# A change to a kernel

A Trainium2 kernel in raw Bass. Each change is traced through the code before it is run; then its result is given, and at the end why.

## The inputs

From the reference program:

~~~python
kernel_name = 'mk_conv_preact_d2_conv_nchw256_r2_e0f8a0'
~~~

The reference program's inputs, by name, type and shape:

~~~text
x: float32 [4, 128, 32, 32]
L0_conv_w_off: float32 [27, 128, 3, 3]
L0_conv_b_off: float32 [27]
L0_conv_weight: float32 [128, 128, 3, 3]
L0_conv_bias: float32 [128]
L0_conv_gamma: float32 [128]
L0_conv_beta: float32 [128]
L1_conv_w1: float32 [128, 128, 3, 3]
L1_conv_gamma1: float32 [128]
L1_conv_beta1: float32 [128]
L1_conv_w2: float32 [128, 128, 3, 3]
L1_conv_gamma2: float32 [128]
L1_conv_beta2: float32 [128]
~~~

## The kernel

This version passes the check below. Parts that the changes do not touch are left out, as marked.

~~~python
from contextlib import ExitStack
import concourse.bass as bass
from concourse import mybir
F32 = mybir.dt.float32
F32R = mybir.dt.float32r
I32 = mybir.dt.int32
ALU = mybir.AluOpType
ACT = mybir.ActivationFunctionType
AX = mybir.AxisListType
B, C, H, W = 4, 128, 32, 32
P = 128
K = 3
TAPS = K * K
HW = H * W
OFFC = 3 * TAPS
GRP = 32
EPS = 1e-5
BIG = 512
FOLDS = 4
REACH = 2
WR, WC = 6, 19
KW = WR * WC
HALF = W // 2
COL0 = (0, W - WC)
PAIRS = (H + K - 1) // 2
CH = (PAIRS + 1) // 2
CHUNKS = B * CH
HAT = TAPS * (WR + WC)
HATS = 4
PATCHES = 4
STACK = 3 * GRP
VSLOTS = 18
WROWS = 8
WGRPS = H // WROWS
SPECULATED = 3
RING = 2
ROWS = H + 2
PW = W + 2
TR = P // W
NT = HW // P
TILES = B * NT
def build(nc, x, w_off, b_off, wd, bias, gamma, beta, w1, g1, be1, w2, g2, be2, out):
# ... lines 43 to 45 left out
    xt = nc.dram_tensor("xt", ((B * (H + K) + K) * W, 2 * P), F32).ap()
    xt_rows = xt.rearrange("(r w) c -> r w c", w=W)
    with ExitStack() as ctx:
        def sb(name, shape, dt=F32, of=None):
            return (of or ctx).enter_context(nc.sbuf_tensor(name, shape, dt))
        def sem(name):
            return ctx.enter_context(nc.semaphore(name))
# ... lines 53 to 70 left out
        zpad = sb("zpad", [K * W, 2 * P])
        ident = sb("ident", [P, P])
        g32 = sb("g32", [P, P])
        g16 = sb("g16", [P, P])
        ones = sb("ones", [P, P])
# ... lines 76 to 121 left out
        PS = ctx.enter_context(nc.psum_tensor("PS", [P, 2 * B, BIG], F32))
        OFF_PS = [PS[0:STACK, 4 + m, :] for m in range(4)]
        OM_PS = [PS[:, 4 + m, 0:4 * STACK].rearrange("p (j y c) -> p j y c", j=4, y=K) for m in range(4)]
        T_PS = [PS[:, 2 * m:2 * m + 2, :].rearrange("p a (k c) -> p (a k) c", c=P) for m in range(2)]
        S_PAIR = [PS[0:KW, u, :].rearrange("p (t n) -> p t n", n=P // 2) for u in range(2)]
        S_LAST = PS[0:KW, 2, 0:P]
        WD_PS = [PS[:, m, 0:K * P] for m in (6, 2, 3)]
        V_PS = [PS[:, 3 + 2 * u:5 + 2 * u, 0:2 * TAPS * HALF] for u in range(2)]
        O_PS = PS[:, 7, 0:WROWS * W]
        Q_PS = PS[:, 2, P:P + K * P]
        FZ_PS = [PS[:, m, 0:P] for m in range(2)]
        FO_PS = [PS[:, 2 + m, 0:P] for m in range(2)]
# ... lines 134 to 139 left out
        gn_in, gn_mean, gn_dev, gn_msq, gn_var, gn_std, gn_ok = (
            sem(n) for n in ("gn_in", "gn_mean", "gn_dev", "gn_msq", "gn_var", "gn_std", "gn_ok"))
# ... lines 142 to 166 left out
        POOL_CHUNKS = 3
        ACT_STORES = (4, 6)
        v_bias, v_gamma, v_beta, v_g1, v_be1, v_g2, v_be2 = (vec[:, i:i + 1] for i in range(7))
        def order(n, b):
            return {GN0: min(b, 2), GN8: 3 + 2 * b, GN1: 4 + 2 * b, BN1: 3 + 2 * B, BN2: 4 + 2 * B}[n]
        IN_LOOP = [(n, b) for b in range(B - 1) for n in (GN8, GN1) if (n, b) != (GN1, B - 2)]
        def images(n, b):
            return slice(b, B if n == GN0 and b == 2 else b + 1)
        def group_sums(n, b):
            at = images(n, b)
            if n == GN0:
                return PS[:, 7, at], PS[:, 7, B + at.start:B + at.stop]
            bank, col = (2, P) if (n, b) in IN_LOOP else (7, 0)
            col += 4 * (2 * b + (n == GN1))
            return PS[:, bank, col:col + 1], PS[:, bank, col + 2:col + 3]
        def scale_of(n, b):
            return nsm[:, n, 8, b:b + 1]
        def shift_of(n, b):
            return nsm[:, n, 9, b:b + 1]
        def inner(img, b):
            r = b % RING * ROWS + 1
            return img[:, r:r + H, 1:1 + W]
        def plain(b):
            return xb[:, b, :]
        def chunk(m, n):
            return m[:, n // 2, (n % 2) * BIG:(n % 2 + 1) * BIG]
        def ychunk(n):
            return plain(n // 2)[:, (n % 2) * BIG:(n % 2 + 1) * BIG]
        def chunk_rows(img, n):
            r = n // 2 % RING * ROWS + 1 + (n % 2) * (H // 2)
            return img[:, r:r + H // 2, 1:1 + W]
        def square(a):
            return a.rearrange("p (h w) -> p h w", w=W)
        def pixels(b):
            r = (K + b * (H + K)) * W
            return xt[r:r + HW, :].rearrange("(k p) c -> p k c", p=P)
        def pairs(n):
            return 1 if n % CH == CH - 1 else 2
        def pair_no(n, u):
            return n // CH * PAIRS + 2 * (n % CH) + u
        def pairs_through(n):
            return pair_no(n, pairs(n) - 1) + 1
        def patches_through(n):
            return sum(16 * 2 * pairs(m) for m in range(n % PATCHES, n + 1, PATCHES))
        def taps_at(n, u):
            s = 4 * (n % CH) + 2 * u
            return (K, TAPS) if s == 0 else (0, 2 * K) if s == H else (0, TAPS)
        def by_pair(m, n):
            return m[:, n % 2, :].rearrange("k (u t p) -> k u t p", u=2, t=TAPS)
        def first_taps(n):
            return min(TAPS - 1, taps_at(n, pairs(n) - 1)[1])
        def om_at(n, ch):
            at = (n % CH) * GRP + ch + 2 * K
            m = omr[:, n // CH, :, :, :].rearrange("p y j c -> p (y j c)")[:, at:at + K * (CH * GRP - K)]
            return m.rearrange("p (y c) -> p y c", y=K)[:, :, 0:K]
        def hat_rows(n):
            return hat[:, n % HATS, 0:TAPS * WR]
        def hat_cols(n):
            return hat[:, n % HATS, TAPS * WR:HAT]
# ... lines 226 to 240 left out
        TAP_ORDER = [[K + 1] + [k for k in range(TAPS) if k != K + 1], [k for k in range(TAPS) if k != K + 1] + [K + 1]]
        def tap_rows(h, k):
            return (1 if (h, k // K) == (0, 0) else 0), H // 2 - (1 if (h, k // K) == (1, K - 1) else 0)
        def tap_out(m, h, k):
            r0, r1 = tap_rows(h, k)
            return square(m)[:, r0:r1, :]
        def tap_in(img, b, h, k):
            r0, r1 = tap_rows(h, k)
            r = b % RING * ROWS + h * (H // 2) + k // K
            return img[:, r + r0:r + r1, k % K:k % K + W]
        PIECES = ((8, 7), (6, 5, 4), (3, 2), (1, 0))
        def piece_at(n, place):
            m = 2 * n + place - 5
            b, r = m // (2 * CH), m % (2 * CH)
            return (b, r // 4, r % 4) if 0 <= b < B and r < 4 * WGRPS else None
        def ends_in(n):
            p = piece_at(n, 0)
            return p[0:2] if p and p[2] == len(PIECES) - 1 else None
        PIECES_SPECULATED = sum(piece_at(n, place) is not None for n in range(SPECULATED) for place in range(2))
        assert PIECES_SPECULATED == 1
        TERN = SPECULATED
        TURNS = [TERN + m for m in (11, 12, 13, 14, 15, 20)]
        woff_sum = PS[:, 0, 0:TAPS * OFFC].rearrange("p (y x o) -> p x y o", y=K, x=K)
        def woff_part(lo):
            return woffT[:, lo, :, :].rearrange("p x (y g) -> p x y g", y=K)[:, :, :, 0:OFFC]
        block = ctx.enter_context(nc.Block())
        @block.sync
        def _(sp):
            for h in range(2):
                sp.dma_start(chunk(xs, h), chunk(x_v, h)).then_inc(x_half[h], 16)
            for b in range(1, B):
                sp.dma_start(xs[:, b, :], x_v[:, b, :]).then_inc(x_in[b], 16)
            sp.dma_start(wraw[0][:, :], w1.rearrange(flat)).then_inc(w1_in, 16)
            sp.dma_start(wraw[1][:, :], w2.rearrange(flat)).then_inc(w2_in, 16)
            for i, v in enumerate((bias, gamma, beta, g1, be1, g2, be2)):
                sp.dma_start(vec[:, i:i + 1], v.rearrange("(c a) -> c a", a=1)).then_inc(vec_in, 16)
            sp.wait_ge(pads, 11)
            for b in range(B + 1):
                r = b * (H + K) * W
                sp.dma_start(xt[r:r + K * W, :], zpad[:, :]).then_inc(zpad_out, 16)
            def store_pixels(b):
                sp.wait_ge(xtlo_ok, b + 1)
                sp.dma_start(pixels(b), xtt[:, b % 2, :, :, :].rearrange("p k a c -> p k (a c)").bitcast(F32)).then_inc(xt_out[b], 16)
            def replicate(b):
                sp.wait_ge(mask_ok, b + 1)
                for ky in range(1, K):
                    for src, dst, j in ((0, ky * GRP, 0), (P - ky * GRP, 0, 1)):
                        n = P - ky * GRP if j == 0 else ky * GRP
                        sp.dma_start(omr[dst:dst + n, b, K - 1 - ky, j:j + H // 4, :],
                                     omr[src:src + n, b, K - 1, 0:H // 4, :]).then_inc(rep_in[b], 16)
            def fetch_patches(n):
                b = n // CH
                if n % CH == 0:
                    sp.wait_ge(xt_out[b], 16)
                if n >= PATCHES:
                    sp.wait_ge(v_mm, pairs_through(n - PATCHES))
                    sp.wait_ge(patch_in[n % PATCHES], patches_through(n - PATCHES))
                for m in range(2 * pairs(n)):
                    r, c = b * (H + K) + 4 * (n % CH) + 2 * (m // 2), COL0[m % 2]
                    sp.dma_start(patch[:, n % PATCHES, m, :, :].rearrange("p a c -> p (a c)").bitcast(F32),
                                 xt_rows[r:r + WR, c:c + WC, :]).then_inc(patch_in[n % PATCHES], 16)
            store_pixels(0)
            replicate(0)
            sp.wait_ge(zpad_out, 16 * (B + 1))
            store_pixels(1)
            fetch_patches(0)
            fetch_patches(1)
            store_pixels(2)
            replicate(1)
            fetch_patches(2)
            store_pixels(3)
            fetch_patches(3)
            for n in range(PATCHES, CHUNKS):
                fetch_patches(n)
                if n - PATCHES in (0, 1):
                    replicate(2 + n - PATCHES)
            for n in range(CHUNKS - PATCHES, CHUNKS):
                sp.wait_ge(patch_in[n % PATCHES], patches_through(n))
            for n in range(2 * B):
                if n not in ACT_STORES:
                    sp.wait_ge(out_ok[n], 1)
                    sp.dma_start(chunk(out_v, n), ychunk(n)).then_inc(out_done, 16)
            sp.wait_ge(out_done, 16 * 2 * B)
        @block.gpsimd
        def _(pool):
            g = nc.gpsimd
            g.memset(ident[:, :], 1.0).then_inc(gps, 1)
            g.memset(g32[:, :], 0.25).then_inc(gps, 1)
            g.memset(g16[:, :], 0.125).then_inc(gps, 1)
            g.iota(ci[:, 0:1], [[0, 1]], base=0, channel_multiplier=1).then_inc(tabs, 1)
            g.iota(coli[:, :], [[-1, K], [1, WC]], base=1, channel_multiplier=0).then_inc(tabs, 1)
            g.iota(rowi[:, :], [[1, WR]], base=-2, channel_multiplier=0).then_inc(tabs, 1)
            pool.wait_ge(gps, 3)
            g.affine_select(out=ident[:, :], in_=ident[:, :], compare_op=ALU.is_equal, fill=0.0, base=0,
                            pattern=[[-1, P]], channel_multiplier=1).then_inc(consts, 1)
            for m, n in ((g32, 4), (g16, 8)):
                v = m[:, :].rearrange("p (g n) -> p g n", n=n)
                g.affine_select(out=v, in_=v, compare_op=ALU.is_ge, fill=0.0, base=0,
                                pattern=[[-n, P // n], [0, n]], channel_multiplier=1).then_inc(gps, 1)
            pool.wait_ge(gps, 5)
            for m, n in ((g32, 4), (g16, 8)):
                v = m[:, :].rearrange("p (g n) -> p g n", n=n)
                g.affine_select(out=v, in_=v, compare_op=ALU.is_ge, fill=0.0, base=n - 1,
                                pattern=[[n, P // n], [0, n]], channel_multiplier=-1).then_inc(consts, 1)
            for img in (xhi, xlo):
                m = img[:, :, :].bitcast(F32)
                by_image = m.rearrange("p (b r) w -> p b r w", b=RING)
                for border in (by_image[:, :, 0, :], by_image[:, :, ROWS - 1, :], by_image[:, :, 1:ROWS - 1, 0:PW:PW - 1]):
                    g.memset(border, 0.0).then_inc(pads, 1)
            for border in (omr[:, :, :, 0:CH:CH - 1, :].rearrange("p b y j c -> p (b y) j c"), omc[:, :, 0:W],
                           omc[:, :, (H + 1) * W:ROWS * W], omr[:, :, K - 1, 1:CH - 1, OFFC:GRP], zpad[:, :]):
                g.memset(border, 0.0).then_inc(pads, 1)
            g.memset(ones[:, :], 1.0).then_inc(consts, 1)
            g.iota(bxi[:, :], [[0, K], [1, K]], base=-1, channel_multiplier=0).then_inc(consts, 1)
            g.iota(colw[:, :], [[1, W]], base=0, channel_multiplier=0).then_inc(consts, 1)
            g.iota(byi[:, :], [[TR, NT], [1, K], [0, K], [1, TR]], base=-1, channel_multiplier=0).then_inc(consts, 1)
            def fold_weights(i, level):
                n = C * TAPS >> level + 1
                if level == 0:
                    pool.wait_ge((w1_in, w2_in)[i], 16)
                else:
                    pool.wait_ge(tern_fold, FOLDS * i + level)
                src = fold[i] if level else wraw[i]
                g.tensor_tensor(fold[i][:, 0:n], src[:, 0:n], src[:, n:2 * n], ALU.add).then_inc(tern_fold, 1)
            def low_parts(b):
                pool.wait_ge(xn_ok, 1) if b == 0 else pool.wait_ge(xn_late, b - 1)
                pool.wait_ge(xhi_ok, b + 1)
                g.tensor_tensor(inner(xlo, b), square(plain(b)), inner(xhi, b), ALU.subtract).then_inc(xlo_pool, 1)
            low_parts(0)
            low_parts(2)
            def distances(n):
                if n == 0:
                    pool.wait_ge(tab_ok, 2)
                if n % CH == 0:
                    pool.wait_ge(rep_in[n // CH], 64)
                if n >= HATS:
                    pool.wait_ge(vt_ok, n - HATS + 1)
                g.tensor_tensor(hat_rows(n).rearrange("p (y x r) -> p y x r", y=K, x=K),
                                om_at(n, 0).unsqueeze(3).to_broadcast([P, K, K, WR]),
                                rtab[:, :].unsqueeze(1).unsqueeze(1).to_broadcast([P, K, K, WR]), ALU.subtract).then_inc(hat_d, 1)
                g.tensor_tensor(hat_cols(n).rearrange("p (y x j) -> p y x j", y=K, x=K),
                                om_at(n, TAPS).unsqueeze(3).to_broadcast([P, K, K, WC]),
                                ctab[:, :, :].unsqueeze(1).to_broadcast([P, K, K, WC]), ALU.subtract).then_inc(hat_d, 1)
            def outer(n):
                pool.wait_ge(hat_d, 2 * n + 2)
                pool.wait_ge(hat_ok, n + 1)
                if n >= 2:
                    pool.wait_ge(vt_ok, n - 1)
                g.tensor_tensor(rowm[:, n % 2, :, :].rearrange("p (y x) r -> p y x r", y=K),
                                hat_rows(n).rearrange("p (y x r) -> p y x r", y=K, x=K),
                                om_at(n, 2 * TAPS).unsqueeze(3).to_broadcast([P, K, K, WR]), ALU.mult).then_inc(rowm_ok, 1)
                pool.wait_ge(rowm_ok, n + 1)
                if n >= 2:
                    pool.wait_ge(s_mm, 3 * (n - 1))
                g.tensor_tensor(vt[:, n % 2, :, :].rearrange("p t (r j) -> p t r j", r=WR),
                                rowm[:, n % 2, :, :].unsqueeze(3).to_broadcast([P, TAPS, WR, WC]),
                                hat_cols(n).rearrange("p (t j) -> p t j", t=TAPS).unsqueeze(2)
                                .to_broadcast([P, TAPS, WR, WC]), ALU.mult).then_inc(vt_ok, 1)
            def add_y(b, h):
                pool.wait_ge(y_norm, b + 1)
                g.tensor_tensor(chunk(xs, 2 * b + h), chunk(xs, 2 * b + h), ychunk(2 * b + h), ALU.add).then_inc(x1_ok, 1)
            for n in range(-5, CHUNKS):
                if 0 <= n + 3 < CHUNKS:
                    outer(n + 3)
                if n + 5 < CHUNKS:
                    distances(n + 5)
                if n == -4:
                    for level in range(FOLDS):
                        fold_weights(0, level)
                if 0 <= n < FOLDS:
                    fold_weights(1, n)
                if n >= CH and n % CH in (7, 8):
                    add_y(n // CH - 1, n % CH - 7)
            for n in range(POOL_CHUNKS):
                pool.wait_ge(f_relu, n + 1)
                g.tensor_tensor(ychunk(n), ychunk(n), chunk(xs, n), ALU.add).then_inc(out_ok[n], 1)
        @block.tensor
        def _(pe):
            t = nc.tensor
            pe.wait_ge(consts, 3)
            pe.wait_ge(woff_in, 16)
            v = woff_raw[:, :].rearrange("o (c k) -> o k c", k=TAPS)
            for k in range(TAPS):
                last = t.transpose(PS[:, 0, k * OFFC:(k + 1) * OFFC], v[:, k, :], ident[0:OFFC, 0:OFFC])
            last.then_inc(woff_t, 1)
            def turn_deformable(m):
                if m == 0:
                    pe.wait_ge(wd_in, 16)
                v = wd_raw[:, :].rearrange("o (c k) -> o k c", k=TAPS)
                for k in range(K * m, K * m + K):
                    last = t.transpose(WD_PS[m][:, (k % K) * P:(k % K + 1) * P], v[:, k, :], ident[:, :])
                last.then_inc(wd_t, 1)
            def group_mean(n, b):
                pe.wait_ge(gn_in, order(n, b) + 1)
                t.matmul(group_sums(n, b)[0], (g16 if n == GN8 else g32)[:, :], mv[:, n, images(n, b), 0],
                         start=True, stop=True).then_inc(gn_mean, 1)
            def group_square(n, b):
                pe.wait_ge(gn_dev, order(n, b) + 1)
                t.matmul(group_sums(n, b)[1], (g16 if n == GN8 else g32)[:, :], nsm[:, n, 1, images(n, b)],
                         start=True, stop=True).then_inc(gn_msq, 1)
            group_mean(GN0, 0)
            group_square(GN0, 0)
            for m in range(K):
                turn_deformable(m)
            def turn_image(b):
                if b < 2:
                    pe.wait_ge(xn_ok, b + 1)
                else:
                    pe.wait_ge(xn_late, b - 1)
                    pe.wait_ge(xtlo_ok, b - 1)
                if b == 1:
                    pe.wait_ge(wd_ok, K)
                for k in range(NT):
                    last = t.transpose(T_PS[b % 2][:, k, :], plain(b)[:, k * P:(k + 1) * P], ident[:, :])
                last.then_inc(xt_mm, 1)
            def offset_part(b, h, part):
                if (b, h, part) == (0, 0, 0):
                    pe.wait_ge(xhi_top, 1)
                elif not part:
                    pe.wait_ge(xhi_ok, b + 1)
                elif b in (0, 2):
                    pe.wait_ge(xlo_pool, b // 2 + 1)
                else:
                    pe.wait_ge(xlo_ok, b // 2 + 1)
                if (b, h) == (1, 0):
                    pe.wait_ge(wd_ok, 1)
                if (b, h) == (1, 1):
                    pe.wait_ge(gn_var, order(GN0, 2) + 1)
                if b >= 2:
                    pe.wait_ge(off_sum, 2 * b + h - 3)
                r = b % RING * ROWS + 1 + h * (H // 2)
                for kx, lo in PASSES[part]:
                    last = t.matmul(OFF_PS[(2 * b + h) % 4], woffT[:, lo, kx, :], (xhi, xlo)[part][:, r:r + H // 2, kx:kx + W],
                                    start=(part, lo, kx) == (0, 0, 0), stop=(part, kx) == (1, K - 1))
                    for sums, n, at in SUMS.get((b, h, part), ()):
                        if (kx, lo) == at:
                            sums(GN0, n)
                if part:
                    last.then_inc(off_mm, 1)
            PASSES = [[(kx, lo) for lo in range(2) for kx in range(K)], [(kx, 0) for kx in range(K)]]
            def turn_offsets(b):
                if b == 0:
                    pe.wait_ge(pads, 11)
                pe.wait_ge(off_tail, 2 * b + 2)
                for step in range(K):
                    if step:
                        pe.wait_ge(off_t, 2 * (K * b + step))
                    for j in range(4):
                        for half in range(2):
                            ky = (step + half) % K
                            at = slice(ky * GRP, ky * GRP + GRP)
                            r = 4 * (4 * half + j) + ky
                            ins = t.transpose(OM_PS[(2 * b + half) % 4][:, j, ky, :], omc[at, b % 2, r * W:r * W + P], ident[at, at])
                            if j == 3:
                                ins.then_inc(off_t, 1)
            SUMS = {(0, 0, 0): ((group_mean, 1, (2, 0)), (group_square, 1, (1, 1))),
                    (1, 0, 0): ((group_mean, 2, (0, 0)), (group_square, 2, (2, 1)))}
            def offset_conv(b, h):
                for part in range(2):
                    offset_part(b, h, part)
            pe.wait_ge(woff_ok, 1)
            pe.wait_ge(pads, 6)
            for part in range(2):
                for h in range(2):
                    offset_part(0, h, part)
            turn_image(0)
            offset_part(1, 0, 0)
            turn_offsets(0)
            offset_part(1, 0, 1)
            turn_image(1)
            offset_conv(1, 1)
            turn_image(2)
            offset_conv(2, 0)
            turn_offsets(1)
            turn_image(3)
            offset_conv(2, 1)
            offset_conv(3, 0)
            def turn_pairs_out(n):
                pe.wait_ge(vt_ok, n + 1)
                if n:
                    pe.wait_ge(slo_ok, 3 * n - 1)
                else:
                    pe.wait_ge(xtlo_ok, B)
                for tap in range(first_taps(n)):
                    for u in range(pairs(n)):
                        at = slice(u * P // 2, (u + 1) * P // 2)
                        ins = t.transpose(S_PAIR[u][:, tap, :], vt[at, n % 2, tap, :], ident[at, at])
                        if tap == first_taps(n) - 1:
                            ins.then_inc(s_mm, 1 if pairs(n) == 2 else 3)
            def turn_last_out(n):
                if pairs(n) == 2:
                    if n:
                        pe.wait_ge(slo_ok, 3 * n)
                    t.transpose(S_LAST, vt[:, n % 2, TAPS - 1, :], ident[:, :]).then_inc(s_mm, 1)
            def sample(n, u):
                if u >= pairs(n):
                    return
                pe.wait_ge(slo_ok, 3 * n + 3)
                pe.wait_ge(patch_in[n % PATCHES], patches_through(n))
                before = [p for p in range(n) if pairs(p) > u]
                if before:
                    pe.wait_ge(vlo_ok, pair_no(before[-1], u) + 1)
                elif n == 0:
                    pe.wait_ge(off_sum, 2 * B - 2 + 2 * u)
                hi, lo = (by_pair(m, n)[:, u, :, :].rearrange("k t (q w) -> k q t w", q=2) for m in (shi, slo))
                t0, t1 = taps_at(n, u)
                for e in range(2):
                    m = 2 * u + e
                    at = (slice(None), slice(None), slice(t0, t1), slice(e * HALF, (e + 1) * HALF))
                    v = V_PS[u][:, e, :].rearrange("c (q t w) -> c q t w", q=2, t=TAPS)[:, :, t0:t1, :]
                    t.matmul(v, patch[:, n % PATCHES, m, 0, :], hi[at], start=True, stop=False)
                    t.matmul(v, patch[:, n % PATCHES, m, 0, :], lo[at], start=False, stop=False)
                    last = t.matmul(v, patch[:, n % PATCHES, m, 1, :], hi[at], start=False, stop=True)
                last.then_inc(v_mm, 1)
            def combine(b, k, piece):
                if piece == 0:
                    pe.wait_ge(vlo_ok, pair_no(CH * b + 2 * k + 1, 1) + 1)
                    if (b, k) != (0, 0):
                        pe.wait_ge(y_ok, WGRPS * b + k)
                if piece == 1:
                    pe.wait_ge(vlo_ok, pair_no(CH * b + 2 * k + 2, 0) + 1)
                for tap in PIECES[piece]:
                    ky, kx = K - 1 - tap // K, tap % K
                    s = (WROWS * k + ky) % 16
                    hi, lo = (m[:, s:s + WROWS, tap, :] for m in (vhi, vlo))
                    w = K * ky + kx
                    t.matmul(O_PS, wdhi[:, w, :], hi, start=(tap == TAPS - 1), stop=False)
                    t.matmul(O_PS, wdhi[:, w, :], lo, start=False, stop=False)
                    last = t.matmul(O_PS, wdlo[:, w, :], hi, start=False, stop=(tap == 0))
                last.then_inc(o_mm, 1)
            def far_turn():
                pe.wait_ge(far_in, 1)
                t.transpose(PS[0:1, 2, P:2 * P], far[:, B:B + 1], ident[:, :]).then_inc(far_t, 1)
            def tern_sums(step):
                if step == 0:
                    pe.wait_ge(tern_in, 1)
                    t.transpose(Q_PS[0:6, 0:P], tw[:, 0:6], ident[:, :]).then_inc(tern_tr, 1)
                else:
                    pe.wait_ge(tern_rd, 1)
                    t.matmul(Q_PS[:, P:P + 12], ones[0:6, :], tw[0:6, 8:20], start=True, stop=True).then_inc(tern_bc, 1)
            def turn_ternary(i):
                pe.wait_ge(tern_ok, i // K + 1)
                if i:
                    pe.wait_ge(q_ok, i)
                v = wraw[i // K][:, :].rearrange("o (c k) -> o k c", k=TAPS)
                for k in range(K):
                    last = t.transpose(Q_PS[:, k * P:(k + 1) * P], v[:, i % K * K + k, :], ident[:, :])
                last.then_inc(q_t, 1)
            def beside(n):
                if n == 1:
                    far_turn()
                    return far_ok, 1
                if n == TERN + 5:
                    tern_sums(0)
                    return tern_rd, 1
                if n == TERN + 6:
                    tern_sums(1)
                    return tern_th, 1
                if n in TURNS:
                    turn_ternary(TURNS.index(n))
                    return q_ok, TURNS.index(n) + 1
                for b in range(B - 1):
                    for m, first in ((GN8, CH * (b + 1) + 3), (GN1, CH * (b + 2) + 1)):
                        if (m, b) in IN_LOOP and n == first:
                            group_mean(m, b)
                            return gn_dev, order(m, b) + 1
                        if (m, b) in IN_LOOP and n == first + 1:
                            group_square(m, b)
                            return gn_var, order(m, b) + 1
                return None
            def slot(n):
                if n >= 0:
                    sample(n, 0)
                if n == 0:
                    turn_offsets(B - 1)
                    turn_pairs_out(n + 2)
                    turn_last_out(n + 2)
                if piece_at(n, 0):
                    combine(*piece_at(n, 0))
                if n >= 0:
                    sample(n, 1)
                used = None
                if n > 0 and n + 1 < CHUNKS:
                    pe.wait_ge(slo_ok, 3 * n + 6)
                    used = beside(n)
                if n and n + 2 < CHUNKS:
                    turn_pairs_out(n + 2)
                if piece_at(n, 1):
                    combine(*piece_at(n, 1))
                if n and n + 2 < CHUNKS:
                    if used:
                        pe.wait_ge(*used)
                    turn_last_out(n + 2)
            def conv_part(q, b, h, part, done):
                src, ready = ((xhi, xhi_ok), (xlo, xlo_ok))[part] if done is c1_mm else ((xhi, r1hi_ok), (xlo, r1lo_ok))[part]
                pe.wait_ge(ready, (B, 2)[part] + b + 1 if done is c1_mm else 2 * b + h + 1 + (h == 0))
                for i, k in enumerate(TAP_ORDER[part]):
                    last = t.matmul(tap_out(PS[:, 2 * b + h, :], h, k), q[:, k, :], tap_in(src, b, h, k),
                                    start=(i == 0 and part == 0), stop=(i == TAPS - 1 and part == 1))
                if part:
                    last.then_inc(done, 1)
            def convolutions():
                between = {(0, 0): [(group_mean, GN1, B - 2)],
# ... lines 644 to 674 left out
            with pe.Else():
                t.matmul(O_PS, wdhi[:, 0, :], vhi[:, 0:WROWS, TAPS - 1, :], start=False, stop=True).then_inc(o_mm, 1)
                pe.wait_ge(shi_ok, 3 * (SPECULATED + 2))
                pe.wait_ge(vt_ok, SPECULATED + 4)
# ... lines 679 to 682 left out
                for b in range(B):
                    with pe.Fori(0, TAPS) as k:
                        it = b * TAPS + k
                        for j in range(NT):
# ... lines 687 to 689 left out
                            win = [xwin[:, part, j % 2, :, :].rearrange("p r w -> p (r w)") for part in range(2)]
                            t.matmul(FZ_PS[j % 2], win[0], n(wdhi), start=True, stop=False)
                            t.matmul(FZ_PS[j % 2], win[1], n(wdhi), start=False, stop=False)
                            t.matmul(FZ_PS[j % 2], win[0], n(wdlo), start=False, stop=True).then_inc(f_zmm, 1)
                        for pt in range(NT):
                            pe.wait_ge(f_z, (it + 1) * NT + 2)
# ... lines 696 to 715 left out
        def _(act):
# ... lines 717 to 725 left out
            def root(n, b):
                if n in (GN8, GN1):
                    act.wait_ge(gn_var, order(n, b) + 1)
                    a.activation(nsm[:, n, 3, images(n, b)], nsm[:, n, 2, images(n, b)], ACT.Sqrt).then_inc(gn_std, 1)
                    return
                if n in (BN1, BN2):
                    act.wait_ge(gn_in, order(n, b) + 1)
                    var = mv[:, n, 0:1, 1]
                else:
                    act.wait_ge(gn_msq, order(n, b) + 1)
                    var = group_sums(n, b)[1]
                a.activation(nsm[:, n, 3, images(n, b)], var, ACT.Sqrt, bias=eps[:, 0:1]).then_inc(gn_std, 1)
            def heads(n, b):
                act.wait_ge(gn_ok, order(n, b) + 1)
                if b >= RING:
                    act.wait_ge(off_mm if n == GN0 else c1_mm, 2 * (b - RING) + 2)
                parts = ((0, H // 2 + 1, xhi_top), (H // 2 + 1, H, xhi_ok)) if (n, b) == (GN0, 0) else ((0, H, xhi_ok),)
                for r0, r1, done in parts:
                    a.activation(inner(xhi, b)[:, r0:r1, :], square(xs[:, b, :])[:, r0:r1, :], ACT.Identity,
                                 bias=shift_of(n, b), scale=scale_of(n, b)).then_inc(done, 1)
            def whole(n, b):
                a.activation(plain(b), xs[:, b, :], ACT.Identity, bias=shift_of(n, b),
                             scale=scale_of(n, b)).then_inc(xn_ok, 1)
            def normalise_y(b):
                act.wait_ge(gn_ok, order(GN8, b) + 1)
                a.activation(plain(b), plain(b), ACT.Identity, bias=shift_of(GN8, b),
                             scale=scale_of(GN8, b)).then_inc(y_norm, 1)
            def tail(n):
                act.wait_ge(off_mm, n + 1)
                b, h = n // 2, n % 2
                if n == 0:
                    act.wait_ge(boff_in, 16)
                if b >= 2 and h == 0:
                    act.wait_ge(off_t, 2 * K * (b - 1))
                a.activation(omc[:, b % 2, (1 + h * (H // 2)) * W:(1 + (h + 1) * (H // 2)) * W], OFF_PS[n % 4],
                             ACT.Identity, bias=boffc[:, 0:1]).then_inc(off_tail, 1)
            def pixels_hi(b):
                act.wait_ge(xt_mm, b + 1)
                if b >= 2:
                    act.wait_ge(xt_out[b - 2], 16)
                a.activation(xtt[:, b % 2, :, 0, :], T_PS[b % 2], ACT.Copy).then_inc(xthi_ok, 1)
            def masks(b):
                act.wait_ge(off_sum, 2 * b + 2)
                v = omr[:, b, K - 1, 0:H // 4, 2 * TAPS:OFFC]
                a.activation(v, v, ACT.Sigmoid).then_inc(mask_ok, 1)
            def hats(n):
                v = hat[:, n % HATS, :]
                act.wait_ge(hat_d, 2 * n + 2)
                a.activation(v, v, ACT.Abs).then_inc(hat_a, 1)
                act.wait_ge(hat_a, n + 1)
                a.activation(v, v, ACT.Relu, scale=-1.0, bias=1.0).then_inc(hat_ok, 1)
            def weights_hi(n):
                act.wait_ge(s_mm, 3 * n + pairs(n) + (pairs(n) == 1) * 2)
                if n >= 2:
                    act.wait_ge(v_mm, pairs_through(n - 2))
                for u in range(pairs(n)):
                    a.activation(by_pair(shi, n)[:, u, 0:first_taps(n), :], S_PAIR[u][:, 0:first_taps(n), :],
                                 ACT.Copy).then_inc(shi_ok, 1 if pairs(n) == 2 else 3)
                if pairs(n) == 2:
                    act.wait_ge(s_mm, 3 * n + 3)
                    a.activation(by_pair(shi, n)[:, :, TAPS - 1, :], S_LAST.rearrange("k (u p) -> k u p", u=2),
                                 ACT.Copy).then_inc(shi_ok, 1)
            def sampled_hi(n, u):
                if u >= pairs(n):
                    return
                act.wait_ge(v_mm, pair_no(n, u) + 1)
                for src, places in v_parts(n, u):
                    last = a.activation(places(vhi), src, ACT.Copy)
                last.then_inc(vhi_ok, 1)
            def output(b, k):
                if k == 0:
                    act.wait_ge(xt_mm, b + 1)
                act.wait_ge(o_mm, len(PIECES) * (WGRPS * b + k + 1))
                a.activation(plain(b)[:, k * WROWS * W:(k + 1) * WROWS * W], O_PS, ACT.Identity, bias=v_bias).then_inc(y_ok, 1)
            def centre_weights(i):
                act.wait_ge(tern_th, 1)
                a.activation(wraw[i][:, :], wraw[i][:, :], ACT.Identity, bias=tw[:, 36 + i:37 + i]).then_inc(tern_c, 1)
            def copy_weights(i):
                act.wait_ge(q_t, i + 1)
                a.activation((q1, q2)[i // K][:, i % K * K:i % K * K + K, :],
                             Q_PS.rearrange("p (k o) -> p k o", k=K), ACT.Copy).then_inc(q_ok, 1)
# ... lines 807 to 836 left out
            def finish():
# ... lines 838 to 847 left out
                for n, hi in [(1, 1), (0, 1), (1, 0)] + [(n, hi) for n in range(2, 2 * B) for hi in (1, 0)]:
                    if (n, hi) == (0, 1):
                        act.wait_ge(r1_first, 1)
                    if hi and n // 2 >= RING:
                        act.wait_ge(c2_mm, 2 * (n // 2 - RING) + 2)
                    dst, src, done = ((chunk(r1, n), PS[:, n, :], r1_ok), (chunk_rows(xhi, n), square(PS[:, n, :]), r1hi_ok))[hi]
                    a.activation(dst, src, ACT.Relu, bias=shift_of(BN1, 0), scale=scale_of(BN1, 0)).then_inc(done, 1)
                root(BN2, 0)
# ... lines 856 to 862 left out
            def deformable_hi(m):
                act.wait_ge(wd_t, m + 1)
                a.activation(wdhi[:, K * m:K * m + K, :], WD_PS[m].rearrange("p (k o) -> p k o", k=K),
                             ACT.Copy).then_inc(wd_hi, 1)
# ... lines 867 to 953 left out
        def _(dve):
            d = nc.vector
            steps = [0]
            def link(ins):
                steps[0] += 1
                ins.then_inc(dch, 1)
                dve.wait_ge(dch, steps[0])
# ... lines 961 to 964 left out
            def small(n, b):
                return [nsm[:, n, i, images(n, b)] for i in range(10)]
            def square_plus(out, a_, c_, scratch):
                if a_.shape[-1] == 1:
                    return d.scalar_tensor_tensor(out=out, in0=a_, scalar=a_, in1=c_, op0=ALU.mult, op1=ALU.add)
                link(d.tensor_tensor(scratch, a_, a_, ALU.mult))
                return d.tensor_tensor(out, scratch, c_, ALU.add)
            def deviation(n, b):
                s = small(n, b)
                dve.wait_ge(gn_mean, order(n, b) + 1)
                d.tensor_scalar(s[4], group_sums(n, b)[0], -1.0, None, ALU.mult)
                link(d.tensor_tensor(s[0], mv[:, n, images(n, b), 0], group_sums(n, b)[0], ALU.subtract))
                square_plus(s[1], s[0], mv[:, n, images(n, b), 1], s[3]).then_inc(gn_dev, 1)
            def variance(n, b):
                s = small(n, b)
                if n in (BN1, BN2):
                    dve.wait_ge(gn_in, order(n, b) + 1)
                    d.tensor_scalar(s[4], mv[:, n, 0:1, 0], -1.0, None, ALU.mult)
                    d.tensor_scalar(s[7], mv[:, n, 0:1, 1], EPS, -0.5, ALU.add, ALU.mult).then_inc(gn_var, 1)
                elif n != GN0:
                    dve.wait_ge(gn_msq, order(n, b) + 1)
                    d.tensor_scalar(s[2], group_sums(n, b)[1], EPS, None, ALU.add)
                    d.tensor_scalar(s[7], group_sums(n, b)[1], EPS, -0.5, ALU.add, ALU.mult).then_inc(gn_var, 1)
# ... lines 988 to 1009 left out
            def half_stats(n, b, h):
                src = xs[:, b, :] if n != GN8 else plain(b)
                return d.bn_stats(st[:, n, 2 * b + h, :], src[:, h * BIG:(h + 1) * BIG])
            def image_stats(n, b, last=True, halves=(0, 1)):
                for h in halves:
                    if (n, b) == (GN0, 0):
                        dve.wait_ge(x_half[h], 16)
                    ins = half_stats(n, b, h)
                link(ins)
                ins = d.bn_aggr(mv[:, n, b, :], st[:, n, 2 * b:2 * b + 2, :])
                if last:
                    ins.then_inc(gn_in, 1)
            def stats_x1(b):
                dve.wait_ge(x1_ok, 2 * b + 2)
                image_stats(GN1, b)
            def tails(n, b):
                dve.wait_ge(xhi_ok, (B if n == GN1 else 0) + b + 1)
                dve.wait_ge(xn_late, b - 1) if (n, b) == (GN0, B - 1) else dve.wait_ge(xn_ok, (2 if n == GN1 else 0) + b + 1)
                d.tensor_tensor(inner(xlo, b), square(plain(b)), inner(xhi, b), ALU.subtract).then_inc(xlo_ok, 1)
            def weights_extreme(m):
                i = m // 2
                if m % 2 == 0:
                    dve.wait_ge((w1_in, w2_in)[i], 16)
                d.tensor_reduce(tw[:, 3 * i + 1 + m % 2:3 * i + 2 + m % 2], wraw[i][:, :], AX.X,
                                (ALU.max, ALU.min)[m % 2]).then_inc(tern_ex, 1)
            def weights_sums():
                dve.wait_ge(tern_fold, 2 * FOLDS)
                for i in range(2):
                    d.tensor_reduce(tw[:, 3 * i:3 * i + 1], fold[i][:, 0:C * TAPS >> FOLDS], AX.X, ALU.add)
                dve.wait_ge(tern_ex, 4)
                v = tw[:, 0:6].rearrange("p (i c) -> p i c", c=3)[:, :, 2]
                d.tensor_scalar(v, v, -1.0, None, ALU.mult).then_inc(tern_in, 1)
            def weights_reduce():
                dve.wait_ge(tern_tr, 1)
                d.tensor_reduce(tw[0:6, 6:7], Q_PS[0:6, 0:P], AX.X, ALU.add)
                link(d.tensor_reduce(tw[0:6, 7:8], Q_PS[0:6, 0:P], AX.X, ALU.max))
                d.tensor_scalar(tw[0:6, 8:14], ident[0:6, 0:6], tw[0:6, 6:7], None, ALU.mult)
                d.tensor_scalar(tw[0:6, 14:20], ident[0:6, 0:6], tw[0:6, 7:8], None, ALU.mult).then_inc(tern_rd, 1)
            def weights_thresholds():
                mean, top, low, third, upper, lower, neg = (tw[:, 24 + 2 * m:26 + 2 * m] for m in range(7))
# ... lines 1050 to 1060 left out
            def below(i):
                dve.wait_ge(tern_c, i + 1)
                dve.wait_ge(tern_th, 1)
                if i:
                    dve.wait_ge(tern_ok, i)
                d.tensor_scalar(wscr[:, :], wraw[i][:, :], tw[:, 34 + i:35 + i], None, ALU.is_lt).then_inc(tern_b, 1)
            def ternary(i):
                dve.wait_ge(tern_b, i + 1)
                d.scalar_tensor_tensor(out=wraw[i][:, :], in0=wraw[i][:, :], scalar=tw[:, 32 + i:33 + i], in1=wscr[:, :],
                                       op0=ALU.is_gt, op1=ALU.subtract).then_inc(tern_ok, 1)
            def tern_step(step):
                if step < 4:
                    weights_extreme(step)
                elif step == 4:
                    weights_sums()
                elif step == 5:
                    weights_reduce()
                elif step == 6:
                    weights_thresholds()
                elif step < 11:
                    (below, ternary)[(step - 7) % 2]((step - 7) // 2)
            def largest(b):
                dve.wait_ge(off_sum, 2 * b + 2)
                ins = d.tensor_reduce(far[:, b:b + 1], omr[:, b, K - 1, 0:H // 4, 0:2 * TAPS], AX.XY, ALU.max,
                                      apply_absolute_value=True)
                if b == B - 1:
                    link(ins)
                    d.tensor_reduce(far[:, B:B + 1], far[:, 0:B], AX.X, ALU.max).then_inc(far_in, 1)
            def reach():
                dve.wait_ge(far_t, 1)
                link(d.tensor_reduce(far[0:1, B + 1:B + 2], PS[0:1, 2, P:2 * P], AX.X, ALU.max))
                d.tensor_scalar(fari[0:1, 0:1], far[0:1, B + 1:B + 2], float(REACH), None, ALU.is_le).then_inc(far_ok, 1)
            def weights_lo(n):
                for u in range(pairs(n)):
                    dve.wait_ge(shi_ok, 3 * n + (u + 1 if pairs(n) == 2 else 3))
                    src, hi, lo = (m[:, 0:first_taps(n), :] for m in (S_PAIR[u], by_pair(shi, n)[:, u, :, :], by_pair(slo, n)[:, u, :, :]))
                    d.tensor_tensor(lo, src, hi, ALU.subtract).then_inc(slo_ok, 1 if pairs(n) == 2 else 3)
                if pairs(n) == 2:
                    dve.wait_ge(shi_ok, 3 * n + 3)
                    d.tensor_tensor(by_pair(slo, n)[:, :, TAPS - 1, :], S_LAST.rearrange("k (u p) -> k u p", u=2),
                                    by_pair(shi, n)[:, :, TAPS - 1, :], ALU.subtract).then_inc(slo_ok, 1)
            def sampled_lo(n, u):
                if u >= pairs(n):
                    return
                dve.wait_ge(vhi_ok, pair_no(n, u) + 1)
                for src, places in v_parts(n, u):
                    last = d.tensor_tensor(places(vlo), src, places(vhi), ALU.subtract)
                last.then_inc(vlo_ok, 1)
# ... lines 1109 to 1128 left out
            def sums_read(n):
                if n == 1:
                    reach()
                if n in (TERN + 5, TERN + 6):
                    tern_step(n - TERN)
                for b in range(B - 1):
                    for m, first in ((GN8, CH * (b + 1) + 3), (GN1, CH * (b + 2) + 1)):
                        if (m, b) in IN_LOOP and n == first:
                            deviation(m, b)
                        if (m, b) in IN_LOOP and n == first + 1:
                            variance(m, b)
            def slot(n):
                if n >= 0:
                    sampled_lo(n, 0)
                    sums_read(n)
                    sampled_lo(n, 1)
                if n + 2 < CHUNKS:
                    weights_lo(n + 2)
                beside(n)
            def finish():
# ... lines 1149 to 1165 left out
                def conv_stats(n, done):
                    for m in range(2 * B):
                        dve.wait_ge(done, m + 1)
                        ins = d.bn_stats(st[:, n, m, :], PS[:, m, :])
                    link(ins)
                    d.bn_aggr(mv[:, n, 0, :], st[:, n, :, :]).then_inc(gn_in, 1)
# ... lines 1172 to 1174 left out
                dve.wait_ge(gn_ok, order(BN1, 0) + 1)
                d.tensor_scalar(chunk(r1, 0), PS[:, 0, :], scale_of(BN1, 0), shift_of(BN1, 0), ALU.mult, ALU.add).then_inc(r1_first, 1)
                dve.wait_ge(r1_first, 1)
                d.tensor_scalar(chunk(r1, 0), chunk(r1, 0), 0.0, None, ALU.max).then_inc(r1_first, 1)
# ... lines 1179 to 1186 left out
                for n in range(2 * B):
                    d.scalar_tensor_tensor(out=ychunk(n), in0=PS[:, n, :], scalar=scale_of(BN2, 0), in1=chunk(r1, n),
                                           op0=ALU.mult, op1=ALU.add).then_inc(f_scaled, 1)
                for n in range(POOL_CHUNKS, 2 * B):
# ... lines 1191 to 1208 left out
            def deformable_lo(m):
                dve.wait_ge(wd_hi, m + 1)
                d.tensor_tensor(wdlo[:, K * m:K * m + K, :], WD_PS[m].rearrange("p (k o) -> p k o", k=K),
                                wdhi[:, K * m:K * m + K, :], ALU.subtract).then_inc(wd_ok, 1)
            def whole_late(b):
                dve.wait_ge(gn_ok, order(GN0, b) + 1)
                d.tensor_scalar(plain(b), xs[:, b, :], scale_of(GN0, b), shift_of(GN0, b), ALU.mult, ALU.add).then_inc(xn_late, 1)
# ... lines 1216 to 1227 left out
            def pixels_lo(b):
                dve.wait_ge(xthi_ok, b + 1)
                d.tensor_tensor(xtt[:, b % 2, :, 1, :], T_PS[b % 2], xtt[:, b % 2, :, 0, :], ALU.subtract).then_inc(xtlo_ok, 1)
            def offsets(n):
                dve.wait_ge(off_t, 2 * K * (n // 2 + 1))
                d.tensor_reduce(omr[:, n // 2, K - 1, 4 * (n % 2):4 * (n % 2) + 4, 0:OFFC],
                                OM_PS[n % 4][:, :, :, 0:OFFC].rearrange("p j y c -> p j c y"), AX.X, ALU.add).then_inc(off_sum, 1)
# ... lines 1235 to 1308 left out
                        def step(ins):
                            done[0] += 1
                            ins.then_inc(f_any, 1)
                            dve.wait_ge(f_any, it * 7 + 1 + done[0])
# ... lines 1313 to 1363 left out
_INS = ["x", "L0_conv_w_off", "L0_conv_b_off", "L0_conv_weight", "L0_conv_bias", "L0_conv_gamma", "L0_conv_beta",
        "L1_conv_w1", "L1_conv_gamma1", "L1_conv_beta1", "L1_conv_w2", "L1_conv_gamma2", "L1_conv_beta2"]
def kernel(**inputs):
# ... lines 1367 to 1371 left out
    for name in _INS:
        arrays[f"in_{name}"] = a = np.ascontiguousarray(inputs[name])
        args.append(nc.dram_tensor(f"in_{name}", a.shape, mybir.dt.from_np(a.dtype), kind="ExternalInput").ap())
    out = nc.dram_tensor("out", (B, C, H, W), F32, kind="ExternalOutput").ap()
# ... lines 1376 to 1379 left out
~~~

## The check

Each version is built for the chip and then run in the instruction-level simulator with its race detector on. The run must end, and the outputs must be finite and agree with the reference within bounds. A version can fail by a data race, a semaphore race, a deadlock, NaN or inf, wrong values, a read of memory that it has not written, or a refusal by the build. The simulator fills memory that was never written with NaN and refuses most reads of bytes that still belong to an earlier tile.

## Change 1, to the kernel above

~~~diff
--- before.py
+++ after.py
@@ -438,8 +438,14 @@
                 pe.wait_ge(gn_dev, order(n, b) + 1)
                 t.matmul(group_sums(n, b)[1], (g16 if n == GN8 else g32)[:, :], nsm[:, n, 1, images(n, b)],
                          start=True, stop=True).then_inc(gn_msq, 1)
+            def idle_products(n):
+                for _ in range(n):
+                    t.matmul(PS[:, 5, 0:P], g32[:, :], ident[:, :], start=True, stop=True)
+            idle_products(3)
             group_mean(GN0, 0)
+            idle_products(1)
             group_square(GN0, 0)
+            idle_products(6)
             for m in range(K):
                 turn_deformable(m)
             def turn_image(b):
~~~

### Trace

1. The diff has one hunk, on the TensorE queue, between the definition of `group_square` and the `turn_deformable` loop. It adds `idle_products(n)`, which issues `t.matmul(PS[:, 5, 0:P], g32[:, :], ident[:, :], start=True, stop=True)` n times. Calls: 3 before `group_mean(GN0, 0)`, 1 before `group_square(GN0, 0)`, 6 before the three `turn_deformable` calls. It touches PSUM bank 5, columns 0 to 127, all partitions, and reads `g32` and `ident`. No semaphore is added or moved.

2. Operand legality. `g32` and `ident` come from `sb("g32", [P, P])` and `sb("ident", [P, P])`, both F32. The stationary operand is 128 x 128, the moving one 128 x 128, the output [128, 128] F32, 512 bytes of a 2 KiB bank. `group_mean` already uses `g32` as an F32 stationary operand with an F32 moving operand. `PS`, `t` and `P` are in scope at the call. Legal.

3. Are the sources written by then? The TensorE queue begins with `pe.wait_ge(consts, 3)`. The GpSimd order of increments on `consts` is: `ident` select 1, final `g32` select 2, final `g16` select 3, then `ones` 4 after the border memsets. At 3 the two matrices are in their final form, and no printed line writes `ident` or `g32` again. All later uses are reads, so the added reads meet no writer.

4. Who owns bank 5? `OFF_PS[1]` is `PS[0:96, 5, :]`; `OM_PS[1]` is bank 5; `V_PS[1]` is banks 5 and 6; the final convolutions use `PS[:, 5, :]`. `T_PS` covers banks 0 to 3, `WD_PS` banks 6, 2, 3, `GN0` sums bank 7, and the offset weights' transposes bank 0. So the ten products share no bank with the group sums that VectorE and ScalarE read from bank 7, nor with bank 0, which is being evacuated, nor with `WD_PS`.

5. Could another engine touch bank 5 while the products run? The first printed ScalarE reader is `tail(1)`, after `act.wait_ge(off_mm, n + 1)` with n = 1, so `off_mm` 2. That increment sits on the last matmul of `offset_part(0, 1, 1)`, far behind the products on the TensorE queue. The Trainium skill's TensorE page states that MATMULs start and complete in program order, so all ten are finished at that increment. `offsets(1)` reads bank 5 only after `off_t` 6, from later transposes still. Lines 134 to 139 are left out and may name more PSUM views; nothing is concluded from them.

6. Do the products leave a value in a later sum? `offset_part(0, 1, 0)` starts with kx = 0, lo = 0 and `start=(part, lo, kx) == (0, 0, 0)`, which is true. The Trainium skill's PSUM page says this clears the written bits of the whole bank over the quadrants written: partitions 0 to 95. It overwrites, and the other eight matmuls accumulate on its result. Nothing is carried over there.

7. Quadrant 3 is not cleared by that. The products leave bits set at columns 0 to 127 of partitions 96 to 127, with values of 0.25 or 0. Next writer there: the transposes into `OM_PS[1]` in `turn_offsets(0)`. Would they add? In the unchanged kernel `turn_offsets(2)` writes `OM_PS[0]` and `OM_PS[1]` again over the same columns, after `turn_offsets(0)` set bits there and only 96-partition offset matmuls came between. If a transpose added onto set bits, image 2 would already be wrong; the check passes, so these transposes overwrite. `V_PS[1]` later opens with `start=True`. Closed.

8. An open group? `start=True, stop=True` each time, and the neighbours are `last.then_inc(woff_t, 1)`, `group_mean` and `group_square`, all in other banks. No accumulation is open in bank 5 at this time.

9. Waits and progress. The products wait on nothing themselves; the first three precede `gn_in` 1 in `group_mean`, the fourth precedes `gn_dev` 1, the last six precede `wd_in` 16. No engine producing these depends on the products. Counts on `gn_mean`, `gn_msq` and `wd_t` stay 1 per intended instruction, so no other wait shifts.

10. Weighing. The results are never read, and the riskiest new access is the write to bank 5 that `tail(1)` and `offsets(1)` later share. It closes by queue order, the `start` flag in `offset_part`, and `act.wait_ge(off_mm, n + 1)`. No fault remains; the forecast is a pass.

Verdict before the run: it passes the check (chance of passing: 95 in 100).

### Result

The version passed the check. It also gave the right result on a Trainium2 chip.

## Why change 1 passed

A near version failed with a data race:

~~~text
PsumBankConflict: PSUM bank conflict (core 0): DVE READ(PS) and the earlier PE WRITE(PS) both use PSUM bank 7, partitions 0-31, and nothing orders them: the earlier instruction is PE instruction #14 and engine DVE is only synchronized with PE instructions through #13.
Prior Instruction I-767 :  PE Matmult out=[dt.float32@PS_set+3712:[[4096, 128], [1, 128]]] in=[dt.float32@ident_set:[[128, 128], [1, 128]], dt.float32@g32_set:[[128, 128], [1, 128]]] start_tensor_calc=True stop_tensor_calc=True tile_size=(128, 128) tile_position=(0, 0) 
[cut]
~~~

From that version to this one:

~~~diff
--- before.py
+++ after.py
@@ -441,5 +441,5 @@
             def idle_products(n):
                 for _ in range(n):
-                    t.matmul(PS[:, 7, P:2 * P], g32[:, :], ident[:, :], start=True, stop=True)
+                    t.matmul(PS[:, 5, 0:P], g32[:, :], ident[:, :], start=True, stop=True)
             idle_products(3)
             group_mean(GN0, 0)
~~~

The ten products are never read, so the risk lies in where they write. Around them bank 7 is live: `group_sums` for `GN0` returns `PS[:, 7, at]` and `PS[:, 7, B + at.start:B + at.stop]`. `deviation` reads the first after `dve.wait_ge(gn_mean, order(n, b) + 1)`, which covers `group_mean` and nothing behind it.

The near version wrote `PS[:, 7, P:2 * P]`. Its message names PE instruction #14 with DVE synchronized through #13. Nine transposes, three products and `group_mean` make 13, so #14 is the single product after it. Its output offset 3712 is 7*512+128, bank 7. The DVE reader is likely `deviation(GN0, 0)`, since the part of the message shown gives it no id; being synchronized through #13, `group_mean`, fits its wait on `gn_mean`. Disjoint columns do not help: the Trainium skill's PSUM page sets the hazard by bank and quadrant, as does the message.

`t.matmul(PS[:, 5, 0:P], ...)` moves the writes to a bank that no printed line reads at that time. The first printed later readers on ScalarE and VectorE are ordered: `tail(1)` waits for `off_mm` 2, and `offsets(1)` for `off_t` 6, both raised by later PE instructions. `start=(part, lo, kx) == (0, 0, 0)` opens the offset sum afresh. The run on the chip was right too.

The trace in hindsight. Step 4 decided it, by placing the products apart from the bank 7 sums; step 5 closed the later readers of bank 5. The recounts hold: ten products, `off_mm` 2, `off_t` 6, eight further matmuls after the opening one. Step 7 rested on a call of `turn_offsets(2)` that is not printed (the printed calls are for 0, 1 and `B - 1`), and on inferring from the passing check that transposes overwrite. The right results in the simulator and on the chip settle that the bits left in partitions 96 to 127 did no harm here; they do not show by which mechanism. The same results show no conflict, on the path run, from any PSUM views that the left-out lines set aside in step 5 may name.

To carry over. When filler matmuls are added between real ones, check by PSUM bank and quadrant, not column, which engine may be reading there: a wait on an earlier matmul's semaphore does not cover a filler queued behind it.
